# A change to a kernel

A Trainium2 kernel in raw Bass. Each change is traced through the code before it is run; then its result is given, and at the end why.

## The inputs

From the reference program:

~~~python
kernel_name = 'mk_decoder_preln_d1_seqx_r8_d22f24'
~~~

The reference program's inputs, by name, type and shape:

~~~text
x: float32 [16, 128, 256]
ctx_1024: float32 [16, 128, 128]
fside_BxSx2_0: float32 [16, 128, 2]
L0_attn_q_w: float32 [256, 256]
L0_attn_q_b: float32 [256]
L0_attn_k_w: float32 [16, 256]
L0_attn_k_b: float32 [16]
L0_attn_v_w: float32 [16, 256]
L0_attn_v_b: float32 [16]
L0_attn_o_w: float32 [256, 256]
L0_attn_o_b: float32 [256]
L0_xattn_Wq: float32 [256, 256]
L0_xattn_Wkv: float32 [128, 512]
L0_xattn_Wout: float32 [256, 256]
L0_xattn_bout: float32 [256]
L0_ffn_router_w: float32 [16, 256]
L0_ffn_w_gate: float32 [16, 256, 176]
L0_ffn_w_up: float32 [16, 256, 176]
L0_ffn_w_down: float32 [16, 176, 256]
L0_ffn_sh_gate: float32 [256, 704]
L0_ffn_sh_up: float32 [256, 704]
L0_ffn_sh_down: float32 [704, 256]
L0_ffn_sh_gate_w: float32 [256, 1]
~~~

## The kernel

This version passes the check below. Parts that the changes do not touch are left out, as marked.

~~~python
from contextlib import ExitStack
import concourse.bass as bass
from concourse import mybir
F32 = mybir.dt.float32
F32R = mybir.dt.float32r
BF16 = mybir.dt.bfloat16
ALU = mybir.AluOpType
ACT = mybir.ActivationFunctionType
AX = mybir.AxisListType
P = 128
NB = 16
D = 256
# ... lines 13 to 22 left out
VW = 32
STACK_DMAS = 6
NE, TOPK, FE = 16, 4, 176
NSH = 4
FH = (NE + NSH) * FE
TOK = NB * P
TT = 512
NT = TOK // TT
CA, CB = 5, 6
CG = CA + CB
UG = CG * NT
# ... lines 34 to 36 left out
LASTC = FH - (FH // P) * P
# ... lines 38 to 42 left out
def need(eng, sem, value):
    if isinstance(value, int) and value <= 0:
        return
    eng.wait_ge(sem, value)
# ... lines 47 to 58 left out
def prepare(nc, io, g, tmp):
    def sb(name, shape, dt=F32):
        return tmp.enter_context(nc.sbuf_tensor(name, shape, dt))
    def sem(name):
        return tmp.enter_context(nc.semaphore(name))
# ... lines 64 to 73 left out
    x, s1, mid, acc = g["x"], g["s1"], g["mid"], g["acc"]
    ident, nident, identb = g["ident"], g["nident"], g["identb"]
    w_in, row_in, pos_in, ob_in, wb_in = (sem(n) for n in ("w_in", "row_in", "pos_in", "ob_in", "wb_in"))
    cleared, built, consts = sem("cleared"), sem("built"), sem("consts")
    wT_done, wT_out, turned, trig_done = (sem(n) for n in ("wT_done", "wT_out", "turned", "trig_done"))
    rows_zero, permuted = sem("rows_zero"), sem("permuted")
    turned_row = sem("turned_row")
    with nc.Block() as block:
        @block.sync
        def _(sp):
            for i, name in enumerate(("q_w", "o_w")):
                sp.dma_start(qo_nat[:, i], io[name].rearrange("(r p) n -> p r n", p=P)).then_inc(w_in, 16)
            for i, name in enumerate(("k_w", "v_w", "router_w")):
                sp.dma_start(kvr_nat[0:UH, i], io[name]).then_inc(w_in, 16)
            sp.dma_start(kvr_nat[NE:NE + 1, 2], io["sh_gate_w"].rearrange("k n -> n k")).then_inc(w_in, 16)
            sp.dma_start(pos[:], io["pos"].rearrange("b p c -> p b c")).then_inc(pos_in, 16)
            for n in range(4):
                sp.dma_start(x[:, 4 * n:4 * n + 4, :], io["x"][4 * n:4 * n + 4].rearrange("b p d -> p b d")).then_inc(g["x_in"][min(n, 1)], 16)
            sp.dma_start(g["ob"][:, 0, :], io["o_b"].rearrange("(a n) -> a n", a=1).partition_broadcast(P)).then_inc(ob_in, 16)
            sp.dma_start(g["ob"][:, 1, :], io["bout"].rearrange("(a n) -> a n", a=1).partition_broadcast(P)).then_inc(ob_in, 16)
            sp.wait_ge(ob_in, 32)
# ... lines 95 to 110 left out
        def _(pool):
            nc.gpsimd.memset(bias_row[:], 0.0).then_inc(rows_zero, 1)
            nc.gpsimd.memset(ident[:], 0.0).then_inc(cleared, 1)
# ... lines 114 to 117 left out
            for t, v in ((ident, 1.0), (nident, -1.0)):
                nc.gpsimd.affine_select(out=t[:], in_=t[:], compare_op=ALU.not_equal, fill=v, base=0,
                                        pattern=[[-1, P]], channel_multiplier=1).then_inc(built, 1)
            nc.gpsimd.affine_select(out=g["mask_q"][:], in_=g["mask_q"][:], compare_op=ALU.is_ge, fill=MASKED, base=0,
                                    pattern=[[0, 4], [-1, P]], channel_multiplier=1).then_inc(built, 1)
            nc.gpsimd.affine_select(out=g["mask_k"][:], in_=g["mask_k"][:], compare_op=ALU.is_ge, fill=MASKED, base=0,
                                    pattern=[[0, 4], [1, P]], channel_multiplier=-1).then_inc(built, 1)
            pool.wait_ge(built, 1)
            nc.gpsimd.tensor_copy(identb[:], ident[:]).then_inc(built, 1)
# ... lines 127 to 132 left out
        def _(dve):
# ... lines 134 to 146 left out
            nc.vector.tensor_scalar(av[:, 0, :, :, 1], pos[:], FREQ1, None, ALU.mult).then_inc(turned, 1)
# ... lines 148 to 151 left out
            nc.vector.tensor_scalar(turns[:], af, 1 / (2 * 3.141592653589793), ROUND, ALU.mult, ALU.add).then_inc(turned, 1)
            dve.wait_ge(turned, 4)
            nc.vector.tensor_scalar(turns[:], turns[:], ROUND, None, ALU.subtract).then_inc(turned, 1)
# ... lines 155 to 157 left out
            nc.vector.scalar_tensor_tensor(a1, tf, -TWO_PI_HI, a1, ALU.mult, ALU.add).then_inc(turned, 1)
            dve.wait_ge(turned, 6)
            nc.vector.scalar_tensor_tensor(a1, tf, -TWO_PI_LO, a1, ALU.mult, ALU.add).then_inc(consts, 1)
# ... lines 161 to 170 left out
            for k in range(KC):
                for r in range(2):
                    nc.vector.tensor_copy(g["wqT"][:, k, :].rearrange("p (d h) -> p h d", h=UH)[:, 8 * r:8 * r + 8, :],
                                          s1[:, 0, P * (2 * k + r):P * (2 * k + r) + P].rearrange("p (h d) -> p h d", d=HD_A)).then_inc(wT_out, 1)
            dve.wait_ge(wT_done, 2)
            nc.vector.tensor_copy(g["woT"][:].rearrange("p k n -> p (k n)"), s1[:, 1, :]).then_inc(wT_out, 1)
# ... lines 177 to 181 left out
            nc.vector.tensor_copy(g["wr"][:], small[:, 2, :, 0:NE + 1]).then_inc(wT_out, 1)
# ... lines 183 to 205 left out
def self_attention(nc, g, tmp):
    def sb(name, shape, dt=F32):
        return tmp.enter_context(nc.sbuf_tensor(name, shape, dt))
    def sem(name):
        return tmp.enter_context(nc.semaphore(name))
    x, s1, s2, mid, acc = g["x"], g["s1"], g["s2"], g["mid"], g["acc"]
# ... lines 212 to 231 left out
    stack_in = [sem(f"stack_in{i}") for i in range(SLOTS)]
    mrow_in = [sem(f"mrow_in{i}") for i in range(SLOTS)]
    (init, ln_stats, ln_aggr, eps_done, rstd_done, xn_done, trx_done, xnT_done, proj_done, qkv_out, q_hi, q_split,
     k_hi, ks_done, ob_added, s1_done, max_done, mx_hi, mx_split, mT_done, mT_out, s2_done, exp_done, pv_done, sums_out, tb_done, rc_done,
     o_normed, trO_done, oT_done, out_done, x_added) = (sem("a_" + n) for n in (
# ... lines 237 to 239 left out
    AHEAD = 4
    LN_AHEAD = 5
    widened, tab_done, tab_out = sem("widened"), sem("tab_done"), sem("tab_out")
# ... lines 243 to 247 left out
    with nc.Block() as block:
        @block.sync
        def _(sp):
            def step(j, c):
                if valid(j, c + 3, NB):
                    b, s, r = at(j, c + 3)
                    sp.wait_ge(q_split, b + 1)
                    need(sp, s2_done, 2 * b - 6)
                    for row, part in ((0, qhi), (32, qhi), (64, qlo)):
                        for k in range(KC):
                            sp.dma_start(qs[row + 8 * k:row + 8 * k + 8, s].bitcast(F32),
                                         part[:, s % 2, k, :].bitcast(F32)).then_inc(stack_in[s], 16)
                if valid(j, c + 1, NB):
                    b, s, r = at(j, c + 1)
                    sp.wait_ge(mT_out, b + 1)
                    sp.dma_start(qs[MROW:MROW + 2, s].bitcast(F32), mT[:, s % 2, :].bitcast(F32)).then_inc(mrow_in[s], 16)
            steps(sp, step, -LN_AHEAD, 1, 2, NB)
        @block.gpsimd
        def _(pool):
            nc.gpsimd.memset(v[:], 1.0).then_inc(init, 1)
            def step(j, c):
                if valid(j, c + 3, NB):
# ... lines 270 to 275 left out
                    nc.gpsimd.tensor_tensor(qhi[:, p].rearrange("p k t -> p (k t)"), qf[:, p].rearrange("p k t -> p (k t)"), g["zero"][:, 0:1].broadcast_to([P, D]), ALU.add).then_inc(q_hi, 1)
                    pool.wait_ge(q_hi, b + 1)
                    nc.gpsimd.tensor_tensor(qlo[:, p], qf[:, p], qhi[:, p].bitcast(F32), ALU.subtract).then_inc(q_split, 1)
# ... lines 279 to 281 left out
                    nc.gpsimd.tensor_tensor(ks[0:96, s], kf[:, p], g["zero"][0:96, 0:1].broadcast_to([96, P]), ALU.add).then_inc(k_hi, 1)
# ... lines 283 to 294 left out
        def _(dve):
            nc.vector.memset(ks[:].bitcast(F32), 1.0).then_inc(init, 1)
            def step(j, c):
                moments, ahead, split, p1, done = (valid(j, c + d, NB) for d in (LN_AHEAD, AHEAD, 3, 2, -1))
# ... lines 299 to 302 left out
                done = done and not (isinstance(b0, int) and b0 < 0)
# ... lines 304 to 310 left out
                if ahead:
                    dve.wait_ge(rstd_done, b + 1)
                    need(dve, trx_done, b - 1)
                    nc.vector.tensor_scalar(xn[:, s % 2, :], x[:, b, :], mv[:, s, 0:1], rstd[:, s, 1:2],
                                            ALU.subtract, ALU.mult).then_inc(xn_done, 1)
                for n in tables(c):
                    need(dve, tab_done, n - 1)
                    for pair in range(2):
                        src = trig[:, n // 4, 4 * (n % 4):4 * (n % 4) + 4, :].unsqueeze(3).broadcast_to([P, 4, 4, UH])
                        nc.vector.tensor_scalar(wide[:, n % 2, :, 64 * pair:64 * pair + 64].rearrange("p b (f h) -> p b f h", h=UH), src,
                                                -1.0 if (n // 4, pair) == (0, 0) else 1.0, None, ALU.mult).then_inc(widened, 1)
# ... lines 322 to 326 left out
                if done:
# ... lines 328 to 332 left out
                    nc.vector.tensor_tensor(o[:, sl0 % 2, :].rearrange("p (g i d) -> p i g d", i=4, g=4), pv[:, :, :, 0:HD_A],
                                            rcv.unsqueeze(3).broadcast_to([P, 4, 4, HD_A]), ALU.mult).then_inc(o_normed, 1)
                row_max(1)
                if split:
                    b3, s3, _ = at(j, c + 3)
                    dve.wait_ge(k_hi, b3 + 1)
                    nc.vector.tensor_tensor(ks[32:64, s3], kf[32:64, s3 % 2], ks[32:64, s3].bitcast(F32), ALU.subtract).then_inc(ks_done, 1)
# ... lines 340 to 349 left out
                if p1:
# ... lines 351 to 354 left out
                    nc.vector.tensor_tensor(mxs[:, sl1 % 2, 1, :], mx[:], mxs[:, sl1 % 2, 0, :], ALU.subtract).then_inc(mx_split, 1)
            steps(dve, step, -LN_AHEAD, 1, 2, NB)
        @block.scalar
        def _(act):
            def step(j, c):
# ... lines 360 to 366 left out
                if valid(j, c - 1, NB):
# ... lines 368 to 370 left out
                    nc.scalar.copy(sums[:], acc[:]).then_inc(sums_out, 1)
                exps(0)
                if valid(j, c - 1, NB):
                    b, s, _ = at(j, c - 1)
                    act.wait_ge(trO_done, b + 1)
                    nc.scalar.copy(oT[:, s % 2].rearrange("p k t -> p (k t)"), mid[:, 0:D]).then_inc(oT_done, 1)
                if valid(j, c + 1, NB):
# ... lines 378 to 382 left out
                    nc.scalar.copy(mT[:, s % 2, :], acc[0:32, 384:512]).then_inc(mT_out, 1)
                exps(1)
                if valid(j, c + AHEAD, NB):
# ... lines 386 to 388 left out
                    nc.scalar.copy(xnT[:, p].rearrange("p k t -> p (k t)"), mid[:, 0:D]).then_inc(xnT_done, 1)
# ... lines 390 to 397 left out
                    nc.scalar.copy(v[:, s, 0:HD_A], mid[:, 384:400]).then_inc(qkv_out, 1)
                for n in tables(c):
                    act.wait_ge(tab_done, n + 1)
                    nc.scalar.copy(rope[:, n // 4, 4 * (n % 4):4 * (n % 4) + 4, :].rearrange("p b t -> p (b t)"),
                                   s2[:, n % 2, 0, :]).then_inc(tab_out, 1)
            steps(act, step, -LN_AHEAD, 1, 2, NB)
        @block.tensor
        def _(pe):
            def step(j, c):
# ... lines 407 to 410 left out
                ahead, p1, pm, p2, done = (valid(j, c + d, NB) for d in (AHEAD, 2, 1, 0, -1))
# ... lines 412 to 418 left out
                    nc.tensor.matmul(s1[:, n % 2, :], g["identb"][:], g["mask_q"][:], start=True, stop=False)
# ... lines 420 to 432 left out
                        nc.tensor.matmul(s2[:, u, q, :], g["identb"][:], g["mask_k"][:], start=True, stop=False)
# ... lines 434 to 436 left out
                def values(u):
# ... lines 438 to 443 left out
                    for q in range(2):
                        row = VW * (2 * u + q)
# ... lines 446 to 453 left out
                            last = nc.tensor.transpose(mid[:, P * k:P * k + P], xn[:, sl3 % 2, P * k:P * k + P], g["ident"][:])
# ... lines 455 to 459 left out
                            last = nc.tensor.transpose(s2[:, n % 2, 0, P * q:P * q + P], wide[:, n % 2, q, :], g["ident"][:])
# ... lines 461 to 481 left out
                        last = nc.tensor.transpose(acc[:, P * i:P * i + P], sums[:, P * i:P * i + P], g["ident"][:])
# ... lines 483 to 489 left out
                        last = nc.tensor.transpose(mid[:, P * k:P * k + P], o[:, sl0 % 2, P * k:P * k + P], g["ident"][:])
# ... lines 491 to 512 left out
def cross_attention(nc, io, g, tmp):
    def sb(name, shape, dt=F32):
        return tmp.enter_context(nc.sbuf_tensor(name, shape, dt))
    def sem(name):
        return tmp.enter_context(nc.semaphore(name))
    x, s1, s2, mid, acc = g["x"], g["s1"], g["s2"], g["mid"], g["acc"]
# ... lines 519 to 544 left out
    q_in = [sem(f"q_in{i}") for i in range(SLOTS)]
    k_in = [sem(f"k_in{i}") for i in range(SLOTS)]
    mrow_in = [sem(f"b_mrow_in{i}") for i in range(SLOTS)]
    ctx_in = [sem(f"ctx_in{i}") for i in range(2)]
    (init, ln_stats, ln_aggr, eps_done, rstd_done, xn_done, trx_done, xcT_done, qk_done, qk_swapped, qk_out, sin_done,
     turned, qk_hi, qk_lo, ob_added, v_done, v_out, s1_done, max_done, mx_hi, mx_split, mT_done, mT_out, s2_done, exp_done,
     q_spread_a, q_spread_p, k_spread_p, k_spread_v, sums_out, tb_done, pv_done, rc_done, o_normed, trO_done, oT_done, out_done, x_added) = (sem("b_s_" + n) for n in (
# ... lines 552 to 555 left out
    LN_AHEAD, PROJ_AHEAD, TURN_AHEAD, V_AHEAD = 7, 6, 5, 2
# ... lines 557 to 564 left out
    def k_spread_half(eng, ops, j, c, u, done):
# ... lines 566 to 570 left out
        ops.tensor_tensor(k_spread[:, s % 2, 8 * u:8 * u + 8, :].rearrange("p (n i) t -> p n i t", n=2),
                          kst[0:MROW, s, 2 * u:2 * u + 2, :].unsqueeze(2).broadcast_to([MROW, 2, 4, P]),
                          of_head[0:MROW].unsqueeze(1).unsqueeze(3).broadcast_to([MROW, 2, 4, P]), ALU.mult).then_inc(done, 1)
    with nc.Block() as block:
        @block.sync
        def _(sp):
            def stack(j, c, dst, w, parts, done):
# ... lines 578 to 580 left out
                sp.wait_ge(qk_lo, bt + 1)
                for n in range(TERMS):
                    sp.dma_start(dst[32 * n:32 * n + 32, s].bitcast(F32),
                                 parts[n][:, par, w, half, :].bitcast(F32)).then_inc(done[s], 16)
            def step(j, c):
# ... lines 586 to 590 left out
                if has(j, c + 1):
                    b, s, r = at(j, c + 1)
                    sp.wait_ge(mT_out, b + 1)
                    sp.dma_start(q_spread[MROW:MROW + 2, s % 2].bitcast(F32), mT[:, s % 2, :].bitcast(F32)).then_inc(mrow_in[s], 16)
                if c % 2 and has(j, c + LN_AHEAD):
                    b, p = batch(j, c + LN_AHEAD)
                    need(sp, trx_done, b - 1)
                    sp.dma_start(ctx[:, p, :], io["ctx"][b]).then_inc(ctx_in[p], 16)
# ... lines 599 to 604 left out
        def _(pool):
            nc.gpsimd.memset(v[:], 1.0).then_inc(init, 1)
            def step(j, c):
                if has(j, c + 1):
# ... lines 609 to 611 left out
                    nc.gpsimd.tensor_tensor(q_spread[0:MROW, s % 2, 8:16, :].rearrange("p (n i) t -> p n i t", n=2),
                                            qst[:, s, 2:4, :].unsqueeze(2).broadcast_to([MROW, 2, 4, P]),
                                            of_head[0:MROW].unsqueeze(1).unsqueeze(3).broadcast_to([MROW, 2, 4, P]), ALU.mult).then_inc(q_spread_p, 1)
                k_spread_half(pool, nc.gpsimd, j, c, 0, k_spread_p)
                if c % 2 == 0 and has(j, c + PROJ_AHEAD):
# ... lines 617 to 619 left out
                    nc.gpsimd.tensor_tensor(by_sin[:].rearrange("p (a t) -> p a t", a=4), swapped[:].rearrange("p (a t) -> p a t", a=4),
                                            g["rope"][:, 0, b, :].unsqueeze(1).broadcast_to([P, 4, P]), ALU.mult).then_inc(sin_done, 1)
                if c % 2 and has(j, c + TURN_AHEAD):
                    b, p = batch(j, c + TURN_AHEAD)
                    pool.wait_ge(qk_hi, b + 1)
                    nc.gpsimd.tensor_tensor(qklo[:, p].rearrange("p a b t -> p (a b t)"), by_cos[:],
                                            qkhi[:, p].rearrange("p a b t -> p (a b t)").bitcast(F32), ALU.subtract).then_inc(qk_lo, 1)
# ... lines 627 to 636 left out
        def _(dve):
            def step(j, c):
                even = c % 2 == 0
                b1, sl1, _ = at(j, c + 2)
                p1, done = has(j, c + 2), has(j, c - 1)
# ... lines 642 to 650 left out
                if done:
# ... lines 652 to 659 left out
                    nc.vector.tensor_tensor(o[:, par, P * half:P * half + P].rearrange("p (i g d) -> p i g d", i=4, g=4), pv[:, :, :, 0:HD_B],
                                            rcv.unsqueeze(3).broadcast_to([P, 4, 4, HD_B]), ALU.mult).then_inc(o_normed, 1)
# ... lines 662 to 681 left out
                if p1:
# ... lines 683 to 686 left out
                    nc.vector.tensor_tensor(mxs[:, sl1 % 2, 1, :], mx[:], mxs[:, sl1 % 2, 0, :], ALU.subtract).then_inc(mx_split, 1)
                k_spread_half(dve, nc.vector, j, c, 1, k_spread_v)
                if ln:
                    dve.wait_ge(rstd_done, b + 1)
                    need(dve, trx_done, b - 1)
                    nc.vector.tensor_scalar(xn[:, p, :], x[:, b, :], mv[:, p, 0:1], rstd[:, p, 1:2],
                                            ALU.subtract, ALU.mult).then_inc(xn_done, 1)
                if even and has(j, c + PROJ_AHEAD):
# ... lines 695 to 697 left out
                    nc.vector.tensor_tensor(by_cos[:].rearrange("p (a t) -> p a t", a=4), mid[:].rearrange("p (a t) -> p a t", a=4),
                                            g["rope"][:, 1, b, :].unsqueeze(1).broadcast_to([P, 4, P]), ALU.mult).then_inc(qk_out, 1)
            steps(dve, step, FIRST, ENTER, LOOPED, LAST)
        @block.scalar
        def _(act):
            def step(j, c):
                even = c % 2 == 0
                def exps(u):
                    if has(j, c):
# ... lines 707 to 709 left out
                        nc.scalar.activation(pt[:, u].rearrange("p h q -> p (h q)"), s2[:, u].rearrange("p a n -> p (a n)"),
# ... lines 711 to 722 left out
                if has(j, c - 1):
# ... lines 724 to 726 left out
                    nc.scalar.copy(sums[:], acc[:]).then_inc(sums_out, 1)
                if even and has(j, c + V_AHEAD):
                    b, p = batch(j, c + V_AHEAD)
                    act.wait_ge(v_done, b + 1)
                    if isinstance(b, int) and b == 0:
                        act.wait_ge(init, 1)
                    nc.scalar.copy(v[:, p, :, 0:HD_B], mid[:, 0:D].rearrange("p (h d) -> p h d", h=NH_B)).then_inc(v_out, 1)
# ... lines 734 to 736 left out
                if not even and has(j, c - 3) and has(j, c - 2):
                    b, p = batch(j, c - 3)
                    act.wait_ge(trO_done, b + 1)
                    nc.scalar.copy(oT[:, p].rearrange("p k t -> p (k t)"), mid[:, 0:D]).then_inc(oT_done, 1)
                if not even and has(j, c + TURN_AHEAD):
                    b, p = batch(j, c + TURN_AHEAD)
                    act.wait_ge(turned, b + 1)
                    if not (isinstance(b, int) and b < 2):
# ... lines 745 to 747 left out
                    nc.scalar.copy(qkhi[:, p].rearrange("p a b t -> p (a b t)"), by_cos[:]).then_inc(qk_hi, 1)
                if even and has(j, c + PROJ_AHEAD):
                    b, p = batch(j, c + PROJ_AHEAD)
                    act.wait_ge(trx_done, b + 1)
                    nc.scalar.copy(xcT[:, p].rearrange("p k t -> p (k t)"), mid[:, 0:3 * P]).then_inc(xcT_done, 1)
                spread_queries((0, 1) if even else (1,))
                if has(j, c + 1):
                    b, s, _ = at(j, c + 1)
                    act.wait_ge(mT_done, b + 1)
                    if not (isinstance(b, int) and b < 2):
                        _, s_2, r_2 = at(j, c - 1)
                        act.wait_ge(mrow_in[s_2], 16 * (r_2 + 1))
                    nc.scalar.copy(mT[:, s % 2, :], acc[0:32, 384:512]).then_inc(mT_out, 1)
                exps(1)
                spread_queries((2, 3))
                if even and has(j, c + PROJ_AHEAD):
# ... lines 764 to 766 left out
                    nc.scalar.copy(swapped[0:64, :], mid[64:P, :])
                    nc.scalar.copy(swapped[64:P, :], mid[0:64, :]).then_inc(qk_swapped, 1)
            steps(act, step, FIRST, ENTER, LOOPED, LAST)
        @block.tensor
        def _(pe):
            def step(j, c):
# ... lines 773 to 778 left out
                def scores(n):
# ... lines 780 to 787 left out
                    nc.tensor.matmul(s1[:, n % 2, :], qst[:, sl1, n, :], k_spread[:, sl1 % 2, 4 * n:4 * n + 4, :],
                                     start=True, stop=True).then_inc(s1_done, 1)
                def shifted(u):
# ... lines 791 to 798 left out
                    for q in range(2):
                        last = nc.tensor.matmul(s2[:, u, q, :], kst[:, sl2, 2 * u + q, :], q_spread[:, sl2 % 2, 8 * u + 4 * q:8 * u + 4 * q + 4, :],
                                                start=True, stop=True)
                    last.then_inc(s2_done, 1)
                def values(u, d):
# ... lines 804 to 814 left out
                    for h in range(8):
                        row, col = VW * (2 * u + h // 4), P * (h % 4)
                        head = UH * half + 4 * (h % 4) + 2 * u + h // 4
                        last = nc.tensor.matmul(acc[row:row + VW, col:col + P], v[:, par, head, :], pt[:, u, h, :],
# ... lines 819 to 835 left out
                if not odd and has(j, c + PROJ_AHEAD):
# ... lines 837 to 841 left out
                    for k in range(KC):
                        nc.tensor.transpose(mid[:, P * k:P * k + P], xn[:, p, P * k:P * k + P], g["ident"][:])
                    nc.tensor.transpose(mid[:, 2 * P:3 * P], ctx[:, p, :], g["ident"][:]).then_inc(trx_done, 1)
                scores(2)
                if odd and has(j, c - 3) and has(j, c - 2):
# ... lines 847 to 850 left out
                    for k in range(KC):
                        last = nc.tensor.transpose(mid[:, P * k:P * k + P], o[:, p, P * k:P * k + P], g["ident"][:])
                    last.then_inc(trO_done, 1)
                shifted(1)
                if has(j, c + 1):
                    pe.wait_ge(mx_split, b2 + 2)
                    need(pe, o_normed, b2)
                    if isinstance(b2, int) and b2 <= 0:
# ... lines 859 to 879 left out
def unit(j, c):
    if c >= UG:
        j, c = j + 1, c - UG
    if isinstance(j, int) and j == NG:
        t, q = divmod(c, CB)
        rows = LASTC if q == CB - 1 else P
        return NG, c, t, q, CG * NG + q, rows, q == 0, q == CB - 1
    if c < CA * NT:
        t, q = divmod(c, CA)
        return j, c, t, q, CG * j + q, P, q == 0, q == CA - 1
    t, q = divmod(c - CA * NT, CB)
    return j, c, t, CB + q, CG * j + CA + q, P, q == 0, q == CB - 1
def mixture(nc, io, g, out, tmp):
    def sb(name, shape, dt=F32):
# ... lines 894 to 918 stand in the diff
    BT = TT // P
    NR = NB // BT
    stats = sb("m_stats", [P, NB, 6])
    mv = sb("m_mv", [P, NB, 2])
    rstd = sb("m_rstd", [P, 2, NB])
    lg = sb("lg", [P, NB, NE])
    pr = sb("pr", [P, NB, NE + 4])
    rest = sb("rest", [P, NB, NE + 4])
# ... lines 927 to 933 stand in the diff
    xn = h[:].rearrange("p a (i d) -> p (a i) d", d=D)
    xf = sg
    lgT = prod
    hhi = sb("h_hi", [P, 4, TT], F32R)
    hlo = sb("h_lo", [P, 4, TT], F32R)
    def mix_steps(eng, step, last):
        for c in range(2):
            step(0, c)
        with eng.Fori(0, NG) as j:
            for c in range(2, UG + 2):
                step(j, c)
        for c in range(NG * UG + 2, last + 1):
            step(c // UG, c % UG) if c < (NG + 1) * UG else step(NG, c - NG * UG)
    def exists(j, c):
        return not isinstance(j, int) or 0 <= UG * j + c < NU
# ... lines 949 to 954 stand in the diff
        if 3 <= c <= 18 and c % 3 == 0:
            return CB + c // 3 - 1, c // 3 - 1, P
        if c >= 24 and c % 4 == 0 and c // 4 - 6 < CA:
            return c // 4 - 6, c // 4 - 6, P
        return None
    def split_count(j, c):
        if isinstance(j, int) and j == NG:
            return CG * NG + CB - 1
        return CG * j + (CA + c // 3 - 1 if c <= 18 else CG + c // 4 - 6)
    def raw_wait(eng, j, c):
        if isinstance(j, int) and j == NG:
            eng.wait_ge(raw_tail, 16)
        else:
            eng.wait_ge(raw_in, 16 * GROUP_DMAS * (2 * j + (2 if c <= 18 else 3)))
    with nc.Block() as block:
        @block.sync
        def _(sp):
            down = io["w_down"].rearrange("e i n -> (e i) n")
            def columns(e, n, lo, first, width):
                for w, name in enumerate(("w_gate", "w_up")):
# ... lines 975 to 980 stand in the diff
                columns(8 * j, 3, 0, 0, FE)
# ... lines 982 to 987 stand in the diff
                row += CA * P
                sp.dma_start(raw_d[:, 0:CB, :], down[row:row + CB * P, :].rearrange("(c p) n -> p c n", p=P)).then_inc(raw_in, 16)
            sp.wait_ge(w_lo, CG * NG)
            for w, name in enumerate(("sh_gate", "sh_up")):
                for k in range(KC):
                    for half in range(2):
                        cols = slice(2 * FE * half, 2 * FE * (half + 1))
                        sp.dma_start(raw_gu[:, w, k, cols], io[name][P * k:P * k + P, cols]).then_inc(raw_in, 16)
            sp.dma_start(raw_d[:, 0:CA, :], io["sh_down"][0:CA * P, :].rearrange("(c p) n -> p c n", p=P)).then_inc(raw_in, 16)
            sp.dma_start(raw_d[0:LASTC, CA, :], io["sh_down"][CA * P:NSH * FE, :]).then_inc(raw_tail, 16)
            for n in range(4):
                sp.wait_ge(x_final, 4 * n + 4)
                sp.dma_start(out[4 * n:4 * n + 4].rearrange("b p d -> p b d"), x[:, 4 * n:4 * n + 4, :]).then_inc(stored, 16)
            sp.wait_ge(stored, 64)
        @block.gpsimd
        def _(pool):
            def split_lo(slot, raw, rows, n):
                pool.wait_ge(w_hi, n + 1)
                nc.gpsimd.tensor_tensor(wgu[:, slot, :, :, 1, 0:rows].rearrange("p w k n -> p (w k) n"),
                                        raw_gu[:, :, :, P * raw:P * raw + rows].rearrange("p w k n -> p (w k) n"),
                                        wgu[:, slot, :, :, 0, 0:rows].rearrange("p w k n -> p (w k) n").bitcast(F32), ALU.subtract)
                nc.gpsimd.tensor_tensor(wd[0:rows, slot, 1, :], raw_d[0:rows, raw, :],
                                        wd[0:rows, slot, 0, :].bitcast(F32), ALU.subtract).then_inc(w_lo, 1)
            for n in range(NR):
                four = slice(BT * n, BT * n + BT)
                pool.wait_ge(ln_aggr, BT * n + BT)
# ... lines 1014 to 1027 stand in the diff
                split_lo(q, q, P, q)
            def step(j, c):
                u = UG * j + c
                if exists(j, c):
                    rows = unit(j, c)[5]
                    pool.wait_ge(h_hi, u + 1)
                    pool.wait_ge(down_done, u - 3 + FREE)
                    nc.gpsimd.tensor_tensor(hlo[0:rows, c % 4, :], h[0:rows, c % 2, :], hhi[0:rows, c % 4, :].bitcast(F32),
                                            ALU.subtract).then_inc(h_lo, 1)
                at = split_at(j, c)
                if at:
                    split_lo(*at, split_count(j, c))
            mix_steps(pool, step, NU - 1)
        @block.scalar
        def _(act):
            def split_hi(slot, raw, rows, n):
                nc.scalar.copy(wgu[:, slot, :, :, 0, 0:rows].rearrange("p w k n -> p (w k) n"),
                               raw_gu[:, :, :, P * raw:P * raw + rows].rearrange("p w k n -> p (w k) n"))
                nc.scalar.copy(wd[0:rows, slot, 0, :], raw_d[0:rows, raw, :]).then_inc(w_hi, 1)
            def logits_out(n):
                act.wait_ge(lgT_done, n + 1)
                need(act, logit_done, n)
                nc.scalar.copy(lgT[0:NE + 1, :], s2[0:NE + 1, 0, 0, :]).then_inc(lgT_out, 1)
            for n in range(NR):
                if n:
                    act.wait_ge(lgT_done, n)
                    act.wait_ge(x_lo, n)
                for a in range(2):
                    act.wait_ge(trx_done, 2 * n + a + 1)
                    src = s1[:, a, :].rearrange("p (i k t) -> p i k t", i=2, k=KC)
                    nc.scalar.copy(xf[:, :, 2 * P * a:2 * P * a + 2 * P].rearrange("p k (i t) -> p i k t", i=2), src).then_inc(x_full, 1)
                    nc.scalar.copy(xhi[:, :, TT * n + 2 * P * a:TT * n + 2 * P * a + 2 * P].rearrange("p k (i t) -> p i k t", i=2), src).then_inc(x_hi, 1)
                logits_out(n)
            act.wait_ge(raw_in, 16 * GROUP_DMAS)
            split_hi(0, 0, P, 0)
            act.wait_ge(r_dve, 2)
            nc.scalar.activation(pr[:, :, 0:NE], lg[:], ACT.Exp).then_inc(r_exp, 1)
            nc.scalar.activation(comb[:, :, NE], logits_ps[:, 0:NB * (NE + 1)].rearrange("p (b e) -> p b e", b=NB)[:, :, NE],
                                 ACT.Exp, scale=-1.0).then_inc(r_exp, 1)
            for q in range(1, CA):
# ... lines 1068 to 1074 stand in the diff
                    rows = unit(j, c)[5]
                    act.wait_ge(gate_done, u + 1)
                    need(act, prod_done, u - 1)
                    nc.scalar.activation(sg[0:rows, c % 2, :], s1[0:rows, c % 2, :], ACT.Silu).then_inc(silu_done, 1)
                jb, cb = back(j, c, 1)
                if exists(jb, cb):
                    rows = unit(jb, cb)[5]
# ... lines 1082 to 1087 stand in the diff
                    act.wait_ge(down_done, FREE + UG * j + (0 if c <= 18 else CA * NT))
                    split_hi(*at, None)
            mix_steps(act, step, NU)
        @block.vector
        def _(dve):
            nc.vector.memset(pr[:, :, NE:NE + 4], -1.0).then_inc(r_dve, 1)
            def moments(n):
                for b in range(BT * n, BT * n + BT):
                    nc.vector.bn_stats(stats[:, b, :], x[:, b, :]).then_inc(ln_stats, 1)
                dve.wait_ge(ln_stats, BT * n + BT)
                for b in range(BT * n, BT * n + BT):
                    nc.vector.bn_aggr(mv[:, b, :], stats[:, b, :]).then_inc(ln_aggr, 1)
            def normalised(n):
                dve.wait_ge(rstd_done, n + 1)
                need(dve, trx_done, 2 * n)
                for i in range(BT):
                    b = BT * n + i
                    last = nc.vector.tensor_scalar(xn[:, i, :], x[:, b, :], mv[:, b, 0:1], rstd[:, 1, b:b + 1], ALU.subtract, ALU.mult)
                last.then_inc(xn_done, 1)
            def lo_parts(n):
                dve.wait_ge(x_hi, 2 * n + 2)
                nc.vector.tensor_tensor(xlo[:, :, TT * n:TT * n + TT], xf[:], xhi[:, :, TT * n:TT * n + TT].bitcast(F32),
                                        ALU.subtract).then_inc(x_lo, 1)
            moments(0)
            for n in range(NR):
                if n + 1 < NR:
                    moments(n + 1)
                normalised(n)
# ... lines 1116 to 1124 stand in the diff
                ins.then_inc(r_dve, 1)
                dve.wait_ge(r_dve, made[0])
            lps = logits_ps[:, 0:NB * (NE + 1)].rearrange("p (b e) -> p b e", b=NB)[:, :, 0:NE]
            wide = lambda a: a.unsqueeze(2).broadcast_to([P, NB, NE])
            dve.wait_ge(logit_done, NR)
            nc.vector.tensor_reduce(red[:, 0, :], lps, AX.X, ALU.max).then_inc(ln_stats, 1)
            dve.wait_ge(ln_stats, NB + 1)
            then(nc.vector.tensor_tensor(lg[:], lps, wide(red[:, 0, :]), ALU.subtract))
            dve.wait_ge(r_exp, 1)
            then(nc.vector.tensor_reduce(red[:, 1, :], pr[:, :, 0:NE], AX.X, ALU.add))
            then(nc.vector.reciprocal(red[:, 1, :], red[:, 1, :]))
            then(nc.vector.tensor_tensor(pr[:, :, 0:NE], pr[:, :, 0:NE], wide(red[:, 1, :]), ALU.mult))
            for b in range(NB):
                last = nc.vector.max(out=top[:, b, :], in_=pr[:, b, 0:NE])
            then(last)
            then(nc.vector.memset(top[:, :, TOPK:8], -1.0))
            for b in range(NB):
                last = nc.vector.match_replace(out=rest[:, b, :], in_to_replace=top[:, b, :], in_values=pr[:, b, :], imm_value=0.0)
            then(last)
            then(nc.vector.tensor_tensor(comb[:, :, 0:NE], pr[:, :, 0:NE], rest[:, :, 0:NE], ALU.subtract))
            then(nc.vector.tensor_reduce(red[:, 2, :], comb[:, :, 0:NE], AX.X, ALU.add))
            then(nc.vector.tensor_scalar(red[:, 2, :], red[:, 2, :], 1e-9, None, ALU.max))
            then(nc.vector.reciprocal(red[:, 2, :], red[:, 2, :]))
            then(nc.vector.tensor_tensor(comb[:, :, 0:NE], comb[:, :, 0:NE], wide(red[:, 2, :]), ALU.mult))
# ... lines 1149 to 1163 stand in the diff
                    rows = unit(j, c)[5]
                    need(dve, h_done, u)
                    dve.wait_ge(silu_done, u + 1)
                    dve.wait_ge(up_done, u + 1)
# ... lines 1168 to 1174 stand in the diff
                    dve.wait_ge(down_done, UG * jb + cb + 1 + FREE)
                    nc.vector.tensor_tensor(y[:, :, TT * t:TT * t + TT], last2[:], y[:, :, TT * t:TT * t + TT], ALU.add).then_inc(y_added, 1)
            mix_steps(dve, step, NU + 1)
            for b in range(NB):
                dve.wait_ge(yt_done, b + 1)
                nc.vector.tensor_tensor(x[:, b, :], s1[:, b % 2, 0:D], x[:, b, :], ALU.add).then_inc(x_final, 1)
        def tiles(j, c):
            if isinstance(j, int) and j == NG:
                return 2 * NT * NG + c // CB
            return 2 * NT * j + (c // CA if c < CA * NT else NT + (c - CA * NT) // CB)
        @block.tensor
        def _(pe):
            def transposes(n):
                pe.wait_ge(xn_done, n + 1)
                need(pe, x_hi, 2 * n)
                for a in range(2):
                    for i in range(2):
                        for k in range(KC):
                            last = nc.tensor.transpose(s1[:, a, D * i + P * k:D * i + P * k + P], xn[:, 2 * a + i, P * k:P * k + P], ident[:])
                    last.then_inc(trx_done, 1)
            transposes(0)
            for n in range(NR):
                pe.wait_ge(x_full, 2 * n + 2)
                for k in range(KC):
                    last = nc.tensor.matmul(s2[0:NE + 1, 0, 0, :], g["wr"][:, k, :], xf[:, k, :], start=(k == 0), stop=(k == KC - 1))
                last.then_inc(lgT_done, 1)
                if n + 1 < NR:
                    transposes(n + 1)
                pe.wait_ge(lgT_out, n + 1)
                for i in range(BT):
                    col = (NE + 1) * (BT * n + i)
                    last = nc.tensor.transpose(logits_ps[:, col:col + NE + 1], lgT[0:NE + 1, P * i:P * i + P], ident[0:NE + 1, 0:NE + 1])
                last.then_inc(logit_done, 1)
            def comb_transposes():
                pe.wait_ge(comb_ready, 1)
# ... lines 1210 to 1219 stand in the diff
                nc.tensor.matmul(ps, w_hi_ap, m_hi, start=start, stop=False)
                nc.tensor.matmul(ps, w_hi_ap, m_lo, start=False, stop=False)
                return nc.tensor.matmul(ps, w_lo_ap, m_hi, start=False, stop=stop)
            def step(j, c):
                u = UG * j + c
                if exists(j, c):
                    gj, gc, t, slot, chunk, rows, first, last_of = unit(j, c)
                    pe.wait_ge(w_lo, chunk + 1)
                    toks = slice(TT * t, TT * t + TT)
                    need(pe, silu_done, u - 1)
                    for w, ps, done in ((0, s1[0:rows, c % 2, :], gate_done), (1, s2[0:rows, c % 2, 0, :], up_done)):
                        if w == 1:
                            need(pe, prod_done, u - 1)
# ... lines 1233 to 1244 stand in the diff
                    if first:
                        pe.wait_ge(y_added, tiles(gj, gc) + 1)
                    pe.wait_ge(h_lo, u - 1)
                    r = cb % 4
                    for m in range(2):
                        last = three(last2[:, m, :], wd[0:rows, slot, 0, P * m:P * m + P], wd[0:rows, slot, 1, P * m:P * m + P],
                                     hhi[0:rows, r, :], hlo[0:rows, r, :], first, last_of)
                    last.then_inc(down_done, 1)
            mix_steps(pe, step, NU + 1)
            pe.wait_ge(silu_done, NU)
            for b in range(NB):
                pe.wait_ge(y_added, (2 * NG + 1) * NT + 1)
                need(pe, x_final, b - 1)
                for m in range(2):
                    last = nc.tensor.transpose(s1[:, b % 2, P * m:P * m + P], y[:, m, P * b:P * b + P], ident[:])
                last.then_inc(yt_done, 1)
def build(nc, io, out):
    with ExitStack() as ctx:
        def sb(name, shape, dt=F32):
            return ctx.enter_context(nc.sbuf_tensor(name, shape, dt))
        g = {
            "x": sb("x_sb", [P, NB, D]),
            "ident": sb("ident", [P, P]), "nident": sb("nident", [P, P]), "identb": sb("identb", [P, P], BF16),
            "ln_eps": sb("ln_eps", [P, 4]), "ln_pow": sb("ln_pow", [P, 4]), "ones_row": sb("ones_row", [1, P]), "zero": sb("zero", [P, 4]),
            "wr": sb("wr", [P, KC, NE + 1]),
            "s1": ctx.enter_context(nc.psum_tensor("s1", [P, 2, 512], F32)),
            "s2": ctx.enter_context(nc.psum_tensor("s2", [P, 2, 2, 512], F32)),
            "x_in": [ctx.enter_context(nc.semaphore(n)) for n in ("first_x_in", "rest_x_in")],
        }
        last2 = ctx.enter_context(nc.psum_tensor("last2", [P, 2, 512], F32))
        g["last2"], g["mid"], g["acc"] = last2, last2[:, 0, :], last2[:, 1, :]
        with ExitStack() as att:
            def sa(name, shape, dt=F32):
                return att.enter_context(nc.sbuf_tensor(name, shape, dt))
# ... lines 1279 to 1304 left out
def kernel(**inputs):
# ... lines 1306 to 1311 left out
    for short, name in _INS:
        a = _np.ascontiguousarray(inputs[name])
        arrays[f"in_{short}"] = a
        io[short] = nc.dram_tensor(f"in_{short}", a.shape, _mybir.dt.from_np(a.dtype), kind="ExternalInput").ap()
    out = nc.dram_tensor("out_0", inputs["x"].shape, _mybir.dt.float32, kind="ExternalOutput").ap()
# ... lines 1317 to 1319 left out
~~~

## The check

Each version is built for the chip and then run in the instruction-level simulator with its race detector on. The run must end, and the outputs must be finite and agree with the reference within bounds. A version can fail by a data race, a semaphore race, a deadlock, NaN or inf, wrong values, a read of memory that it has not written, or a refusal by the build. The simulator fills memory that was never written with NaN and refuses most reads of bytes that still belong to an earlier tile.

## Change 1, to the kernel above

~~~diff
--- before.py
+++ after.py
@@ -894,25 +894,29 @@
         return tmp.enter_context(nc.sbuf_tensor(name, shape, dt))
     def sem(name):
         return tmp.enter_context(nc.semaphore(name))
-    x, ident, identb, s1, s2, last2 = g["x"], g["ident"], g["identb"], g["s1"], g["s2"], g["last2"]
+    x, ident, s1, s2, last2 = g["x"], g["ident"], g["s1"], g["s2"], g["last2"]
     NSLOT = 2 * CB
     xhi = sb("xhi", [P, KC, TOK], F32R)
     xlo = sb("xlo", [P, KC, TOK], F32R)
     y = sb("y", [P, 2, TOK])
-    combT = sb("combT", [96, TOK], BF16)
-    sel = sb("sel", [96, FH], BF16)
+    ROWS = NE + NSH
+    stored_weights = nc.dram_tensor("token_weights", [ROWS, TOK], F32, kind="Internal").ap()
+    combT = sb("combT", [ROWS, 2, TT])
+    per_row = sb("per_row", [P, 4, TT])
     wgu = sb("wgu", [P, NSLOT, 2, KC, 2, P], F32R)
     wd = sb("wd", [P, NSLOT, 2, D], F32R)
     raw_gu = sb("raw_gu", [P, 2, KC, RAW])
     raw_d = sb("raw_d", [P, CB, D])
     logits_ps, yT = last2[:, 1, :], last2
-    raw_in, sel_ok, w_hi, w_lo = sem("raw_in"), sem("sel_ok"), sem("w_hi"), sem("w_lo")
+    raw_in, w_hi, w_lo = sem("raw_in"), sem("w_hi"), sem("w_lo")
+    weights_stored = [sem(f"weights_stored{i}") for i in range(2)]
+    wide_in = [sem(f"wide_in{i}") for i in range(4)]
     (ln_stats, ln_aggr, eps_done, rstd_done, xn_done, trx_done, x_full, x_hi, x_lo, lgT_done, lgT_out, logit_done) = (sem("m_" + n) for n in (
         "ln_stats", "ln_aggr", "eps_done", "rstd_done", "xn_done", "trx_done", "x_full", "x_hi", "x_lo", "lgT_done", "lgT_out", "logit_done"))
     r_dve, r_exp, comb_trans, comb_out = sem("r_dve"), sem("r_exp"), sem("comb_trans"), sem("comb_out")
     (gate_done, up_done, silu_done, prod_done, h_done, h_hi, h_lo, down_done, y_added) = (sem("u_" + n) for n in (
         "gate_done", "up_done", "silu_done", "prod_done", "h_done", "h_hi", "h_lo", "down_done", "y_added"))
-    y_zero, yt_done, x_final, stored = sem("y_zero"), sem("yt_done"), sem("x_final"), sem("stored")
+    yt_done, x_final, stored = sem("yt_done"), sem("x_final"), sem("stored")
     comb_ready, raw_tail = sem("comb_ready"), sem("raw_tail")
     GROUP_DMAS = 9
     FREE = 4
@@ -927,7 +931,6 @@
     top = sb("top", [P, NB, 8])
     red = sb("red", [P, 4, NB])
     comb = sb("comb", [P, NB, NE + NSH])
-    c3 = sb("c3", [P, NB, 96], BF16)
     sg = sb("silu_gate", [P, 2, TT])
     prod = sb("prod", [P, TT])
     h = sb("h_full", [P, 2, TT])
@@ -949,6 +952,22 @@
     def back(j, c, n):
         c -= n
         return (j, c) if c >= 0 else (j - 1, c + UG)
+    def pieces(j, c):
+        slot, rows = unit(j, c)[3], unit(j, c)[5]
+        start = P * (slot if slot < CB else CA + slot - CB)
+        found, row = [], 0
+        while row < rows:
+            e = (start + row) // FE
+            end = min(rows, FE * (e + 1) - start)
+            found.append((row, end, e))
+            row = end
+        return found
+    def wide_loads(j, c):
+        if c >= UG:
+            j, c = j + 1, c - UG
+        def loads(g, last):
+            return sum(len(pieces(g, i)) for i in range(c % 4, last + 1, 4))
+        return loads(0, UG - 1) * j + loads(j if isinstance(j, int) else 0, c)
     def split_at(j, c):
         if isinstance(j, int) and j == NG:
             return (CB - 1, CB - 1, LASTC) if c == 2 else None
@@ -975,6 +994,10 @@
                     for k in range(KC):
                         sp.dma_start(raw_gu[:, w, k, lo:lo + n * width].rearrange("p (e i) -> p e i", e=n),
                                      io[name][e:e + n, P * k:P * k + P, first:first + width].rearrange("e p i -> p e i")).then_inc(raw_in, 16)
+            def store_weights():
+                for n in range(NT):
+                    sp.wait_ge(comb_out, n + 1)
+                    sp.dma_start(stored_weights[:, TT * n:TT * n + TT], combT[:, n % 2, :]).then_inc(weights_stored[n % 2], 16)
             for j in range(NG):
                 need(sp, w_lo, CG * j)
                 cut = CA * P - 3 * FE
@@ -982,6 +1005,8 @@
                 columns(8 * j + 3, 1, 3 * FE, 0, cut)
                 row = CG * P * j
                 sp.dma_start(raw_d[:, 0:CA, :], down[row:row + CA * P, :].rearrange("(c p) n -> p c n", p=P)).then_inc(raw_in, 16)
+                if j == 0:
+                    store_weights()
                 sp.wait_ge(w_lo, CG * j + CA)
                 columns(8 * j + 3, 1, 0, cut, FE - cut)
                 columns(8 * j + 4, 4, FE - cut, 0, FE)
@@ -1014,14 +1039,6 @@
                 nc.gpsimd.tensor_tensor(rstd[:, 0, four], mv[:, four, 1], g["ln_eps"][:, 0:1].broadcast_to([P, BT]), ALU.add).then_inc(eps_done, 1)
                 pool.wait_ge(eps_done, n + 1)
                 nc.gpsimd.tensor_tensor(rstd[:, 1, four], rstd[:, 0, four], g["ln_pow"][:, 0:1].broadcast_to([P, BT]), ALU.pow).then_inc(rstd_done, 1)
-            nc.gpsimd.memset(c3[:], 0.0).then_inc(y_zero, 1)
-            nc.gpsimd.memset(sel[:], 1.0).then_inc(sel_ok, 1)
-            pool.wait_ge(sel_ok, 1)
-            nc.gpsimd.affine_select(out=sel[0:32], in_=sel[0:32], compare_op=ALU.is_ge, fill=0.0, base=0,
-                                    pattern=[[1, FH]], channel_multiplier=-FE).then_inc(sel_ok, 1)
-            pool.wait_ge(sel_ok, 2)
-            nc.gpsimd.affine_select(out=sel[0:32], in_=sel[0:32], compare_op=ALU.is_ge, fill=0.0, base=FE - 1,
-                                    pattern=[[-1, FH]], channel_multiplier=FE).then_inc(sel_ok, 1)
             nc.gpsimd.memset(y[:, 0], 0.0).then_inc(down_done, FREE)
             nc.gpsimd.memset(y[:, 1], 0.0).then_inc(y_added, 1)
             for q in range(CA):
@@ -1068,7 +1085,19 @@
                 split_hi(q, q, P, q)
             for n in range(4):
                 act.wait_ge(comb_trans, n + 1)
-                nc.scalar.copy(combT[:, TT * n:TT * n + TT], s2[0:96, n % 2, 1, 0:TT // 2].bitcast(BF16)).then_inc(comb_out, 1)
+                need(act, weights_stored[n % 2], 16 * (n // 2))
+                nc.scalar.copy(combT[:, n % 2, :], s2[0:ROWS, n % 2, 1, :]).then_inc(comb_out, 1)
+            def spread_weights(j, c):
+                if exists(j, c):
+                    t = unit(j, c)[2]
+                    for first, last, e in pieces(j, c):
+                        row = e + 8 * (j + 1 if c >= UG else j)
+                        act.dma_start(per_row[first:last, c % 4, :],
+                                      stored_weights[bass.ds(row, 1), TT * t:TT * t + TT].partition_broadcast(last - first)).then_inc(wide_in[c % 4], 16)
+            act.wait_ge(weights_stored[0], 32)
+            act.wait_ge(weights_stored[1], 32)
+            for c in range(3):
+                spread_weights(0, c)
             def step(j, c):
                 u = UG * j + c
                 if exists(j, c):
@@ -1082,6 +1111,7 @@
                     act.wait_ge(h_done, u)
                     act.wait_ge(down_done, u - 4 + FREE)
                     nc.scalar.copy(hhi[0:rows, cb % 4, :], h[0:rows, cb % 2, :]).then_inc(h_hi, 1)
+                spread_weights(j, c + 3)
                 at = split_at(j, c)
                 if at:
                     raw_wait(act, j, c)
@@ -1116,9 +1146,6 @@
                 if n:
                     lo_parts(n - 1)
             lo_parts(NR - 1)
-            dve.wait_ge(sel_ok, 3)
-            nc.vector.tensor_copy(sel[32:64], sel[0:32]).then_inc(sel_ok, 1)
-            nc.vector.tensor_copy(sel[64:96], sel[0:32]).then_inc(sel_ok, 1)
             made = [1]
             def then(ins, *more):
                 made[0] += 1
@@ -1149,15 +1176,7 @@
             dve.wait_ge(r_exp, 2)
             then(nc.vector.tensor_scalar(red[:, 3, :], comb[:, :, NE], 1.0, None, ALU.add))
             then(nc.vector.reciprocal(red[:, 3, :], red[:, 3, :]))
-            then(nc.vector.tensor_copy(comb[:, :, NE:NE + NSH], red[:, 3, :].unsqueeze(2).broadcast_to([P, NB, NSH])))
-            dve.wait_ge(y_zero, 1)
-            for i in range(3):
-                part = nc.vector.tensor_copy(c3[:, :, 32 * i:32 * i + NE + NSH], comb[:])
-                if i == 2:
-                    part.then_inc(comb_ready, 1)
-                else:
-                    then(part)
-                    then(nc.vector.tensor_tensor(comb[:], comb[:], c3[:, :, 32 * i:32 * i + NE + NSH], ALU.subtract))
+            nc.vector.tensor_copy(comb[:, :, NE:NE + NSH], red[:, 3, :].unsqueeze(2).broadcast_to([P, NB, NSH])).then_inc(comb_ready, 1)
             def step(j, c):
                 u = UG * j + c
                 if exists(j, c):
@@ -1168,7 +1187,8 @@
                     nc.vector.tensor_tensor(prod[0:rows, :], s2[0:rows, c % 2, 0, :], sg[0:rows, c % 2, :], ALU.mult).then_inc(prod_done, 1)
                     dve.wait_ge(prod_done, u + 1)
                     need(dve, h_lo, u - 1)
-                    nc.vector.tensor_tensor(h[0:rows, c % 2, :], s2[0:rows, c % 2, 1, :], prod[0:rows, :], ALU.mult).then_inc(h_done, 1)
+                    dve.wait_ge(wide_in[c % 4], 16 * wide_loads(j, c))
+                    nc.vector.tensor_tensor(h[0:rows, c % 2, :], per_row[0:rows, c % 4, :], prod[0:rows, :], ALU.mult).then_inc(h_done, 1)
                 jb, cb = back(j, c, 2)
                 if exists(jb, cb) and unit(jb, cb)[7]:
                     gj, gc, t = unit(jb, cb)[0:3]
@@ -1210,10 +1230,8 @@
                 for n in range(4):
                     need(pe, comb_out, n - 1)
                     for q in range(4):
-                        last = nc.tensor.transpose(s2[0:96, n % 2, 1, 0:TT // 2].bitcast(BF16)[:, P * q:P * q + P], c3[:, 4 * n + q, :], identb[:])
+                        last = nc.tensor.transpose(s2[0:ROWS, n % 2, 1, P * q:P * q + P], comb[:, 4 * n + q, :], ident[:])
                     last.then_inc(comb_trans, 1)
-                pe.wait_ge(sel_ok, 5)
-                pe.wait_ge(comb_out, 4)
             pe.wait_ge(x_lo, NR)
             pe.wait_ge(x_hi, NB // 2)
             def three(ps, w_hi_ap, w_lo_ap, m_hi, m_lo, start, stop):
@@ -1233,12 +1251,9 @@
                         for k in range(KC):
                             last = three(ps, wgu[:, slot, w, k, 0, 0:rows], wgu[:, slot, w, k, 1, 0:rows], xhi[:, k, toks], xlo[:, k, toks],
                                          k == 0, k == KC - 1)
-                        if w == 0:
-                            last.then_inc(gate_done, 1)
+                        last.then_inc(done, 1)
                     if isinstance(u, int) and u == 0:
                         comb_transposes()
-                    need(pe, h_done, u - 1)
-                    nc.tensor.matmul(s2[0:rows, c % 2, 1, :], sel[:, bass.ds(P * chunk, rows)], combT[:, toks], start=True, stop=True).then_inc(up_done, 1)
                 jb, cb = back(j, c, 2)
                 if exists(jb, cb):
                     gj, gc, t, slot, chunk, rows, first, last_of = unit(jb, cb)
~~~

### Trace

1. Hunks in order.
 - Names: `identb`, `sel`, `sel_ok`, `y_zero`, `c3` go. New: DRAM `stored_weights` [20, 2048], `combT` [20, 2, 512] F32, `per_row` [128, 4, 512] F32, `weights_stored[2]`, `wide_in[4]`.
 - `pieces` and `wide_loads` are new Python helpers.
 - SP: `store_weights`, called once at j == 0 before the `w_lo` wait.
 - Pool: the memsets and selects of `c3` and `sel` go.
 - ACT: the `combT` copy changes; `spread_weights` adds DMAs into `per_row[.., c % 4]`.
 - DVE: the `sel` copies and the three-part bf16 split go; `comb_ready` moves to the last `comb` write; h reads `per_row`.
 - PE: fp32 transposes of `comb`; the select matmul, its `h_done` wait and the `sel_ok` and `comb_out` waits go; `up_done` is raised by the up matmuls.

2. Constants. FH = 20*176 = 3520 and LASTC = 64. UG = 44. Two routed groups of 11 chunks cover 2816 rows (16 experts), so NG = 2. The shared tail is 6 chunks by 4 token tiles, so NU = 88 + 24 = 112. UG is a multiple of 4, so slot `c % 4` equals u % 4 everywhere.

3. Space. Per partition, 4096 + 7040 + 3072 = 14208 bytes go and 4096 + 8192 = 12288 come, so the total shrinks. Semaphores grow by four.

4. Does `pieces` pick the right expert? `start = P * (slot if slot < CB else CA + slot - CB)`: slot 6 gives 5*128 = 640, slot 11 gives 1280. A group has 1408 = 8*176 rows, and `row = e + 8 * (...)`. Chunk 1 has rows 128..255, giving (0, 48, e=0) and (48, 128, e=1). The old selects kept 0 <= f - 176e <= 175, the same map. In the tail, slot 5 starts at 640 with 64 rows, e = 3, row 19. The pieces cover 0..rows, so h reads no unwritten partition of `per_row`.

5. Loop wrap. In the Fori, c runs 2..45 and the spread reaches c = 48, which `unit` maps to j+1, c 0..4 under the routed layout. For j = 1 that is really the shared group. There t = 0, q = 0..4 and 128 rows in both layouts (divmod by 5 or by 6), and the largest row is 16 + (512+127)//176 = 19, inside 20. The last in-loop load is unit 44+48 = 92; the tail's first step is (2,2), loading 88+5 = 93. The prologue loads 0, 1, 2, then steps 0 and 1 load 3 and 4, and the loop's c = 2 loads 5. Every unit is loaded once; the tail is stopped by `exists` at 111.

6. Do the counts of `wide_in` match? `wide_loads` takes whole groups times j plus the residue's pieces up to c. For j = 0, c = 0: one piece, wait 16. For c = 4: slot 4, rows 512..639, e = 2 up to 528 and then e = 3, two pieces, wait 48. For c = 44 in the loop it becomes j+1, c = 0: one group's count plus 1. For j = 2, `loads(2, c)` uses the tail's own pieces. The wait equals every load issued through that unit.

7. Can a later load fill the count early, or overwrite a slot in use? Two DMAs in flight sharing a semaphore is a hazard the Trainium skill states in its DMA page: the later one's early engine completions can fill the count before the earlier one has landed. Unit u+4 is issued in ACT step s = u+1, after `act.wait_ge(h_done, u)`, whose u there is s; so h of unit s-1 is complete, and that h waited for all earlier loads of this slot. Step 0 has no back unit but loads slot 3 for the first time; step 1 waits `h_done >= 1`, then loads unit 4 into slot 0. So in flight there are only one unit's pieces, all required by the wait. Both the refill hazard and the count hazard close on that `h_done` wait.

8. Round trip through DRAM. SP waits `comb_out` n+1, then stores `combT[:, n % 2]`. ACT refills slot n % 2 for n = 2 and 3 after `weights_stored[n % 2]` reaches 16; the second increment cannot precede that refill. ACT waits for 32 on both before any load, so each semaphore's full count is required, and DRAM reads follow landed writes.

9. Deadlock? SP stops in `store_weights` with its nine first-half DMAs issued (4 + 4 + 1 = `GROUP_DMAS`). ACT's splits for q 0..4 need just those. PE's unit 0 needs `w_lo >= 1`, then runs `comb_transposes`, which needs `comb_ready` from DVE; that needs `r_exp`, raised by ACT before it waits on `comb_trans`. Transposes n = 2 wait `comb_out` 1; ACT's copy n = 2 waits the store of n = 0. All move forward. Later second-half loads are merely delayed. DVE's h(u) needs a load issued at ACT step u-3, and ACT step s needs only h(s-1), so no cycle forms.

10. PSUM. Transposes write `s2[0:20, n % 2, 1, ...]`, fp32 [128,20] to [20,128], four filling one 2 KiB bank. ACT reads bank (n%2, 1) after `comb_trans`; PE reuses it after `need(pe, comb_out, n - 1)`. Dropping the final `comb_out, 4` wait leaves no later writer of those banks, since the select matmul is gone. Dropping `h_done` on PE: up matmuls write `s2[.., c % 2, 0, :]` under `need(pe, prod_done, u - 1)`, and gate under `silu_done`. Down matmuls still wait `h_lo`.

11. Were the removed DVE waits carrying other order? `comb_ready` now rides on the copy of column 16 onward. Earlier writes of columns 0..15 went through `then`, which waits for itself, and `red[:, 3]` likewise. Hence PE sees all of `comb`. The h instruction keeps `prod_done` and `h_lo` waits, and both SBUF inputs start at partition 0.

12. Legality. DMAs from ACT are hardware-generated without cast or transpose. `partition_broadcast` of a [1, n] DRAM row is the form used for `o_b`; the row through `bass.ds` is a register expression like the old `bass.ds(P * chunk, rows)`. Token order: `comb[:, 4n+q]` lands at column 512n + 128q, which matches `TT * t`.

13. Weighing. No fault was found. The riskiest new access is the refill of `per_row[.., c % 4, :]` three steps ahead, closed by `act.wait_ge(h_done, u)` placed just before `spread_weights(j, c + 3)`. The remaining doubt is the builder's treatment of many register-addressed ACT DMAs in the loop. The forecast is a pass.

Verdict before the run: it passes the check (chance of passing: 84 in 100).

### Result

The version passed the check.

## Why change 1 passed

A near version failed with a semaphore race:

~~~text
SemaphoreRace: Activation (I-5734) waits for semaphore $216 weights_stored >= 16, which can be met by SP (I-5218) (incremented it to 16) and also by SP (I-5220) (incremented it to 32): on hardware the wait may pass after either.
~~~

From that version to this one:

~~~diff
--- before.py
+++ after.py
@@ -910,5 +910,5 @@
     logits_ps, yT = last2[:, 1, :], last2
     raw_in, w_hi, w_lo = sem("raw_in"), sem("w_hi"), sem("w_lo")
-    weights_stored = sem("weights_stored")
+    weights_stored = [sem(f"weights_stored{i}") for i in range(2)]
     wide_in = [sem(f"wide_in{i}") for i in range(4)]
     (ln_stats, ln_aggr, eps_done, rstd_done, xn_done, trx_done, x_full, x_hi, x_lo, lgT_done, lgT_out, logit_done) = (sem("m_" + n) for n in (
@@ -998,5 +998,5 @@
                 for n in range(NT):
                     sp.wait_ge(comb_out, n + 1)
-                    sp.dma_start(stored_weights[:, TT * n:TT * n + TT], combT[:, n % 2, :]).then_inc(weights_stored, 16)
+                    sp.dma_start(stored_weights[:, TT * n:TT * n + TT], combT[:, n % 2, :]).then_inc(weights_stored[n % 2], 16)
             for j in range(NG):
                 need(sp, w_lo, CG * j)
@@ -1086,5 +1086,5 @@
             for n in range(4):
                 act.wait_ge(comb_trans, n + 1)
-                need(act, weights_stored, 16 * (n - 1))
+                need(act, weights_stored[n % 2], 16 * (n // 2))
                 nc.scalar.copy(combT[:, n % 2, :], s2[0:ROWS, n % 2, 1, :]).then_inc(comb_out, 1)
             def spread_weights(j, c):
@@ -1095,5 +1095,6 @@
                         act.dma_start(per_row[first:last, c % 4, :],
                                       stored_weights[bass.ds(row, 1), TT * t:TT * t + TT].partition_broadcast(last - first)).then_inc(wide_in[c % 4], 16)
-            act.wait_ge(weights_stored, 64)
+            act.wait_ge(weights_stored[0], 32)
+            act.wait_ge(weights_stored[1], 32)
             for c in range(3):
                 spread_weights(0, c)
~~~

The easiest place to break is the two-slot `combT` ring: ACT may refill slot `n % 2` only after SP's earlier store from that slot has landed. The rule, from the message and the Trainium skill's DMA page, is that a wait must not be fillable by another DMA's increment of the same semaphore that is ordered neither after the wait nor after the increments the wait counts.

In the near version the `>= 16` wait is ACT's for n = 2, from `16 * (n - 1)`. Stores n = 0 and n = 1 could both be outstanding by then, since each needs only `comb_out` n + 1 and ACT's copies 0 and 1 precede that wait. Both raised the one semaphore, to 16 and 32, so the wait did not identify store 0. Those are likely I-5218 and I-5220; the message names SP but not n. On a chip, engine completions of store 1 could fill the count early (skill page; not run).

Here `.then_inc(weights_stored[n % 2], 16)` and `need(act, weights_stored[n % 2], 16 * (n // 2))` leave one possible source. Store 2 uses semaphore 0 but waits for `comb_out` 3, which ACT raises only after its own n = 2 wait. Slot 1 behaves the same way with store 3 and `comb_out` 4. Both final waits of 32 require all stores.

The `per_row` ring has a like guard: `act.wait_ge(h_done, u)` precedes `spread_weights(j, c + 3)`.

The trace in hindsight. The forecast was right. Step 8 decided it: "the second increment cannot precede that refill" is exactly what the near version lacked. Step 7 closed the same hazard for `wide_in`. Step 13 ranked `per_row` as riskiest, while the near run broke on the store semaphore.

Step 9 is false in "ACT step s needs only h(s-1)": the step also waits `gate_done` u + 1, `prod_done` u - 1, `down_done` u - 4 + FREE, and raw loads on split steps. The run still ended, so no deadlock arose.

The pass settles step 13's doubt about register-addressed ACT DMAs for the build and simulator. Step 2's NG = 2 is inferred, its definition being left out.

To carry over. When a change adds a small ring whose slots are released by DMA completions, check for each wait whether another DMA already allowed in flight raises the same semaphore without being ordered after the increments the wait counts. A semaphore per slot works when the slot's next DMA cannot issue until after that wait.
